# A change to a kernel

A Trainium2 kernel in Tile for eight cores. Each change is traced through the code before it is run; then its result is given, and at the end why.

## The inputs

From the reference program:

~~~python
kernel_name = 'mk_macaron_d1_jaxref_r4_83dea8'
~~~

The reference program's inputs, by name, type and shape, before any split over the cores:

~~~text
L0_attn_x: bfloat16 [4, 512, 512]
L0_attn_qkv_w: bfloat16 [16, 48]
L0_attn_conv_w0: bfloat16 [8, 1, 3, 3]
L0_attn_conv_b0: bfloat16 [8]
L0_attn_conv_w1: bfloat16 [8, 1, 3, 3]
L0_attn_conv_b1: bfloat16 [8]
L0_attn_proj_w: bfloat16 [16, 16]
L0_attn_proj_b: bfloat16 [16]
L0_attn_ln_w: bfloat16 [16]
L0_attn_ln_b: bfloat16 [16]
L0_ffn_w12: bfloat16 [8, 512, 512]
L0_ffn_w3: bfloat16 [8, 512, 256]
L0_ffn_router_w: bfloat16 [8, 512]
L0_ffn_expert_bias: bfloat16 [8]
L0_ffn_sw1: bfloat16 [2048, 512]
L0_ffn_sw2: bfloat16 [2048, 512]
L0_ffn_sw3: bfloat16 [512, 2048]
~~~

## The kernel

This version passes the check below.

~~~python
import concourse.bass as bass
import concourse.tile as tile
from concourse import mybir
from concourse.libnrt import PhysicalAddress, logical_to_physical_core_id
from concourse.kernels.custom_comms.operand import get_peer_info
BF = mybir.dt.bfloat16
F32 = mybir.dt.float32
I32 = mybir.dt.int32
AF = mybir.ActivationFunctionType
OP = mybir.AluOpType
X = mybir.AxisListType.X
ALL = ("core_a", "core_b", "hbm")
GROUP = [list(range(8))]
def input_shard_spec():
    return {
        "L0_attn_x": (("core_a", "core_b"), "hbm", None),
        "L0_ffn_w12": (ALL, None, None),
        "L0_ffn_w3": (ALL, None, None),
        "L0_ffn_sw1": (ALL, None),
        "L0_ffn_sw2": (ALL, None),
        "L0_ffn_sw3": (None, ALL),
    }
def drain(gen):
    for _ in gen:
        pass
def merge(main, side, rate):
    due = 0.0
    for _ in main:
        due += rate
        while due >= 1:
            next(side, None)
            due -= 1
def chain(*gens):
    for g in gens:
        yield from g
def dram(ap, off, dims):
    return bass.AP(ap, off, dims)
def kernel(tc, ins, outs):
    nc = tc.nc
    V, S, G, T = nc.vector, nc.scalar, nc.gpsimd, nc.tensor
    x = ins["L0_attn_x"]
    out = outs[0]
    from contextlib import ExitStack
    ET = mybir.EngineType
    st = ExitStack()
    with st:
        cst = st.enter_context(tc.sbuf_pool(name="cst", bufs=1))
        wk = st.enter_context(tc.sbuf_pool(name="wk", bufs=2))
        hp = st.enter_context(tc.sbuf_pool(name="hp", bufs=3))
        ps = st.enter_context(tc.psum_pool(name="ps", bufs=2))
        ldst = st.enter_context(ExitStack())
        ld = ldst.enter_context(tc.sbuf_pool(name="ld", bufs=1))
        st.enter_context(tc.manual_schedule(engines={ET.PE, ET.DVE, ET.Activation, ET.Pool, ET.SP}))
        mU = [cst.tile([128, 1024], BF, name=f"mU{i}") for i in range(4)]
        mD = [cst.tile([128, 512], BF, name=f"mD{i}") for i in range(4)]
        wG0 = cst.tile([128, 8, 512], BF, name="wG0")
        wU0 = cst.tile([128, 8, 512], BF, name="wU0")
        wU = [None] + [cst.tile([128, 8, 1024], BF, name=f"wU{i}") for i in range(1, 4)]
        wD = [cst.tile([128, 8, 512], BF, name=f"wD{i}") for i in range(4)]
        pairs = [(wG0, mU[0][:, 0:512]), (wU0, mU[0][:, 512:1024]), (wD[0], mD[0][:])]
        for i in range(1, 4):
            pairs += [(wU[i], mU[i][:]), (wD[i], mD[i][:])]
        gather = ExitStack()
        cc = gather.enter_context(tc.collective(replica_groups=GROUP, shared_outs=[w[:] for w, _ in pairs],
                                                sems=len(pairs)))
        def bcast(lo, hi):
            for n in range(lo, hi):
                w, m = pairs[n]
                cc.remote_dma_broadcast_einops(w[:], m, remote_sem=cc.sems[n], repeat="R p f -> S p R f")
        xt = cst.tile([128, 2, 512], BF, name="xt")
        s1n = ld.tile([128, 2, 512], BF, name="s1n")
        s2n = ld.tile([128, 2, 512], BF, name="s2n")
        s3n = ld.tile([128, 4, 256], BF, name="s3n")
        w12n = ld.tile([128, 4, 512], BF, name="w12n")
        w3n = ld.tile([128, 4, 256], BF, name="w3n")
        def load_x(t, eng, hts):
            for ht in hts:
                src = x[0, t * 128:(t + 1) * 128, :].rearrange("(cc q) d -> cc q d", cc=4)
                src = src[:, ht * 8:(ht + 1) * 8, :]
                eng.dma_start(out=xt[ht * 32:(ht + 1) * 32, t, :], in_=src)
        nc.sync.dma_start(out=s1n[:, 0, :], in_=ins["L0_ffn_sw1"][0:128, :])
        nc.scalar.dma_start(out=s2n[:, 0, :], in_=ins["L0_ffn_sw2"][0:128, :])
        load_x(0, nc.sync, (0, 1))
        load_x(1, nc.scalar, (2, 3))
        nc.sync.dma_start(out=s3n[:], in_=ins["L0_ffn_sw3"].rearrange("(k p) h -> p k h", p=128))
        load_x(1, nc.sync, (0, 1))
        nc.sync.dma_start(out=s1n[:, 1, :], in_=ins["L0_ffn_sw1"][128:256, :])
        nc.sync.dma_start(out=s2n[:, 1, :], in_=ins["L0_ffn_sw2"][128:256, :])
        nc.sync.dma_start(out=w12n[:], in_=ins["L0_ffn_w12"][0].rearrange("(c p) d -> p c d", p=128))
        nc.sync.dma_start(out=w3n[:], in_=ins["L0_ffn_w3"][0].rearrange("(k p) h -> p k h", p=128))
        ones = cst.tile([128, 128], BF, name="ones")
        ident = cst.tile([128, 128], BF, name="ident")
        avg = cst.tile([128, 128], BF, name="avg")
        G.memset(ones[:], 1.0)
        G.affine_select(out=ident[:], in_=ones[:], pattern=[[-1, 128]], compare_op=OP.is_equal,
                        fill=0.0, base=0, channel_multiplier=1)
        load_x(0, G, (2, 3))
        mhalf = cst.tile([128, 2], F32, name="mhalf")
        tab = cst.tile([128, 1], F32, name="tab")
        V.memset(tab[:], 0.0)
        V.memset(mhalf[:], -0.5)
        V.memset(avg[:], 1.0 / 128)
        rwT = cst.tile([128, 4, 8], BF, name="rwT")
        rwn = ld.tile([8, 512], BF, name="rwn")
        nc.sync.dma_start(out=rwn[:], in_=ins["L0_ffn_router_w"][:, :])
        ebias = cst.tile([128, 8], BF, name="ebias")
        nc.sync.dma_start(out=ebias[:], in_=dram(ins["L0_ffn_expert_bias"], 0, [[0, 128], [1, 8]]))
        qw = ins["L0_attn_qkv_w"]
        pw = ins["L0_attn_proj_w"]
        wrep = ld.tile([128, 48], BF, name="wrep")
        nc.sync.dma_start(out=wrep[:], in_=dram(qw, 0, [[0, 8], [48, 16], [1, 48]]))
        prep = ld.tile([128, 2, 16], BF, name="prep")
        for b in range(2):
            nc.sync.dma_start(out=prep[:, b, :], in_=dram(pw, b * 128, [[0, 16], [16, 8], [1, 16]]))
        p8 = ld.tile([8, 2, 16], BF, name="p8")
        nc.sync.dma_start(out=p8[:], in_=dram(pw, 0, [[16, 8], [128, 2], [1, 16]]))
        wvT = ld.tile([8, 2, 16], BF, name="wvT")
        for b in range(2):
            nc.sync.dma_start(out=wvT[:, b, :], in_=dram(qw, 32 + b * 8, [[1, 8], [48, 16]]))
        cw = ld.tile([8, 2, 9], BF, name="cw")
        nc.sync.dma_start(out=cw[:, 0, :], in_=dram(ins["L0_attn_conv_w0"], 0, [[9, 8], [1, 9]]))
        nc.sync.dma_start(out=cw[:, 1, :], in_=dram(ins["L0_attn_conv_w1"], 0, [[9, 8], [1, 9]]))
        cb = ld.tile([8, 2, 1], BF, name="cb")
        nc.sync.dma_start(out=cb[:, 0, :], in_=dram(ins["L0_attn_conv_b0"], 0, [[1, 8], [1, 1]]))
        nc.sync.dma_start(out=cb[:, 1, :], in_=dram(ins["L0_attn_conv_b1"], 0, [[1, 8], [1, 1]]))
        pb = ld.tile([128, 16], BF, name="pb")
        lnw = cst.tile([128, 16], BF, name="lnw")
        lnb = cst.tile([128, 16], BF, name="lnb")
        for t_, n_ in ((pb, "proj_b"), (lnw, "ln_w"), (lnb, "ln_b")):
            nc.sync.dma_start(out=t_[:], in_=dram(ins["L0_attn_" + n_], 0, [[0, 128], [1, 16]]))
        def up(i, r, g, k):
            if i == 0:
                return (wG0, wU0)[g][:, r, k * 128:(k + 1) * 128]
            o = (g * 4 + k) * 128
            return wU[i][:, r, o:o + 128]
        def turn_up(i):
            for g in range(2):
                tp = ps.tile([128, 4, 128], BF, name="tp", tag="at", bufs=3)
                for k in range(4):
                    blk = (s1n, s2n)[g][:, i, k * 128:(k + 1) * 128] if i < 2 else \
                        w12n[:, g * 2 + i - 2, k * 128:(k + 1) * 128]
                    T.transpose(tp[:, k, :], blk, ident[:])
                dst = mU[i][:, g * 512:(g + 1) * 512].rearrange("p (n f) -> p n f", n=4)
                (S.copy if g else V.tensor_copy)(out=dst, in_=tp[:])
        def turn_down(i):
            tp = ps.tile([128, 4, 128], BF, name="tp", tag="at", bufs=3)
            for k in range(4):
                o = (i % 2) * 128
                T.transpose(tp[:, k, :], (s3n if i < 2 else w3n)[:, k, o:o + 128], ident[:])
            dst = mD[i][:].rearrange("p (n f) -> p n f", n=4)
            (V.tensor_copy if i % 2 else S.copy)(out=dst, in_=tp[:])
        def transposed(src, nm):
            tp_ = ps.tile([128, 4, 128], BF, name=nm + "tp", tag="at", bufs=3)
            for k in range(4):
                T.transpose(tp_[:, k, :], src[:, k * 128:(k + 1) * 128], ident[:])
            return tp_
        def stats(src, nm):
            bs = wk.tile([128, 6], F32, name=nm + "bs", tag="bs")
            V.bn_stats(out=bs[:], in_=src)
            mv = wk.tile([128, 2], F32, name=nm + "mv", tag="mv")
            V.bn_aggr(out=mv[:], in_=bs[:])
            rs = wk.tile([128, 1], F32, name=nm + "rs", tag="rs")
            V.tensor_scalar(out=rs[:], in0=mv[:, 1:2], scalar1=1e-5, scalar2=None, op0=OP.add)
            G.tensor_tensor(out=rs[:], in0=rs[:], in1=mhalf[:, 0:1], op=OP.pow)
            return mv, rs
        def normalise(src, dst, mv, rs):
            V.tensor_scalar(out=dst, in0=src, scalar1=mv[:, 0:1], scalar2=rs[:], op0=OP.subtract, op1=OP.mult)
        def turned(xn, nm):
            tp_ = transposed(xn, nm)
            xT = wk.tile([128, 4, 128], BF, name=nm + "xT", tag="xT")
            V.tensor_copy(out=xT[:], in_=tp_[:])
            return xT
        def rsqrt(v, nm, n=32):
            y = wk.tile([128, n], F32, name=nm + "ry", tag=f"ry{n}")
            a = wk.tile([128, n], F32, name=nm + "ra", tag=f"ra{n}")
            V.tensor_scalar(out=y[:].bitcast(I32), in0=v[:].bitcast(I32), scalar1=1, scalar2=None,
                            op0=OP.logical_shift_right)
            V.tensor_scalar(out=y[:].bitcast(I32), in0=y[:].bitcast(I32), scalar1=-1, scalar2=0x5f3759df,
                            op0=OP.mult, op1=OP.add)
            for _ in range(2):
                V.tensor_tensor(out=a[:], in0=y[:], in1=y[:], op=OP.mult)
                V.scalar_tensor_tensor(out=a[:], in0=a[:], scalar=-0.5, in1=v[:], op0=OP.mult, op1=OP.mult)
                V.scalar_tensor_tensor(out=y[:], in0=a[:], scalar=1.5, in1=y[:], op0=OP.add, op1=OP.mult)
            return y
        def router(xT, nm, cB):
            lg = ps.tile([128, 8], F32, name=nm + "lg", tag="at", bufs=3)
            for k in range(4):
                T.matmul(lg[:], lhsT=xT[:, k, :], rhs=rwT[:, k, :], start=(k == 0), stop=(k == 3))
            sc = wk.tile([128, 8], F32, name=nm + "sc", tag="sc")
            S.activation(out=sc[:], in_=lg[:], func=AF.Tanh, scale=0.5)
            yield
            V.tensor_scalar(out=sc[:], in0=sc[:], scalar1=0.5, scalar2=0.5, op0=OP.mult, op1=OP.add)
            sel = wk.tile([128, 8], F32, name=nm + "sel", tag="sel")
            V.tensor_tensor(out=sel[:], in0=sc[:], in1=ebias[:], op=OP.add)
            m8 = wk.tile([128, 8], F32, name=nm + "m8", tag="m8")
            V.max(out=m8[:], in_=sel[:])
            sm = wk.tile([128, 1], F32, name=nm + "sm", tag="sm")
            V.scalar_tensor_tensor(out=sel[:], in0=sel[:], scalar=m8[:, 1:2], in1=sc[:], op0=OP.is_ge, op1=OP.mult,
                                   accum_out=sm[:])
            V.tensor_scalar(out=sm[:], in0=sm[:], scalar1=1e-9, scalar2=None, op0=OP.add)
            V.reciprocal(out=sm[:], in_=sm[:])
            comb = wk.tile([128, 8], BF, name=nm + "comb", tag="comb")
            V.tensor_scalar(out=comb[:], in0=sel[:], scalar1=sm[:], scalar2=None, op0=OP.mult)
            yield
            yield
            for half in range(2):
                bp = ps.tile([128, 4, 128], F32, name=nm + "bp", tag="at", bufs=3)
                for e in range(4):
                    T.matmul(bp[:, e, :], lhsT=comb[:, half * 4 + e:half * 4 + e + 1].broadcast_to([128, 128]),
                             rhs=ident[:], start=True, stop=True)
                S.copy(out=cB[:, half * 4:half * 4 + 4, :], in_=bp[:])
                yield
        def new_cB(nm):
            return wk.tile([128, 8, 128], BF, name=nm + "cB", tag="cB")
        def new_acc(nm, w=512):
            return ps.tile([128, w], F32, name=nm + "acc", tag="acc", bufs=2)
        class Tile:
            def __init__(self, nm, xT, cB, acc, keep=None, split=False):
                self.nm, self.xT, self.cB, self.acc, self.keep, self.split = nm, xT, cB, acc, keep, split
                self.n = 0
        def units(f, chunk, qs=range(4)):
            return [(f, chunk, q) for q in qs]
        def ffn(items, lag=2, gate_first=0):
            pend = []
            def down():
                f, i, q, h = pend.pop(0)
                for r2 in range(2):
                    T.matmul(f.acc[:], lhsT=h[:, r2, :], rhs=wD[i][:, 2 * q + r2, 0:f.acc.shape[-1]],
                             start=(f.n == 0), stop=(f.n == 31))
                    f.n += 1
            def half(gu, f, i, q, g):
                for r2 in range(2):
                    for k in range(4):
                        T.matmul(gu[:, r2, g, :], lhsT=up(i, 2 * q + r2, g, k), rhs=f.xT[:, k, :],
                                 start=(k == 0), stop=(k == 3))
            def new_gu(f):
                return ps.tile([128, 2, 2, 128], F32, name=f.nm + "gu", tag="gu", bufs=3)
            early = []
            for f, i, q in items[:gate_first]:
                early.append(new_gu(f))
                half(early[-1], f, i, q, 0)
            for item in items:
                if item is None:
                    while pend:
                        down()
                    continue
                if isinstance(item, int):
                    lag = item
                    continue
                if callable(item):
                    item()
                    continue
                f, i, q = item
                if early:
                    gu = early.pop(0)
                else:
                    gu = new_gu(f)
                    half(gu, f, i, q, 0)
                half(gu, f, i, q, 1)
                sg = hp.tile([128, 2, 128], BF, name=f.nm + "sg", tag="sg")
                S.activation(out=sg[:], in_=gu[:, :, 0, :], func=AF.Silu)
                E = G if f.split else V
                u = gu[:, :, 1, :]
                if f.split:
                    us = hp.tile([128, 2, 128], BF, name=f.nm + "us", tag="us")
                    S.copy(out=us[:], in_=u)
                    u = us[:]
                if i >= 2:
                    E.tensor_tensor(out=sg[:], in0=sg[:], in1=f.cB[:, 2 * q:2 * q + 2, :], op=OP.mult)
                if f.keep is None:
                    h = hp.tile([128, 2, 128], BF, name=f.nm + "h", tag="h", bufs=9)
                else:
                    h = f.keep[i * 4 + q]
                E.tensor_tensor(out=h[:], in0=sg[:], in1=u, op=OP.mult)
                pend.append((f, i, q, h))
                if len(pend) > lag:
                    down()
                yield
            while pend:
                down()
        def attention(t, x1, out_, on_pe):
            nm = f"a{t}"
            y1 = wk.tile([128, 512], BF, name=nm + "y1", tag="y1")
            mv, rs = stats(x1, nm)
            yield
            normalise(x1, y1[:], mv, rs)
            yield
            yield
            tp_ = transposed(y1, nm)
            yT, yM, yP = yts[t]
            for jb in range(4):
                S.copy(out=yT[:, jb, :].rearrange("p (c h k) -> p h c k", c=4, h=4),
                       in_=tp_[:, jb, :].rearrange("p (h c k) -> p h c k", h=4, c=4))
            yb = [y[:].rearrange("p a (c r) -> p (a c) r", c=4) for y in (yM, yT, yP)]
            G.tensor_copy(out=yb[0][:, :, 4:32], in_=yb[1][:, :, 0:28])
            G.tensor_copy(out=yb[2][:, :, 0:28], in_=yb[1][:, :, 4:32])
            yield
            def rows(jb, d):
                return (yM, yT, yP)[d + 1][:, jb, :]
            qkv0 = wk.tile([128, 4, 192], BF, name=nm + "qkv0", tag="qkv0")
            for jh in range(2):
                a0 = ps.tile([128, 2, 192], F32, name=nm + "a0", tag="at", bufs=3)
                for j2 in range(2):
                    T.matmul(a0[:, j2, :], lhsT=rows(jh * 2 + j2, 0), rhs=wa0[:], start=True, stop=True)
                S.copy(out=qkv0[:, jh * 2:jh * 2 + 2, :], in_=a0[:])
            qkv1 = wk.tile([128, 3, 256], BF, name=nm + "qkv1", tag="qkv1")
            for qs in ((0, 1), (2,)):
                a1 = ps.tile([128, len(qs), 256], F32, name=nm + "a1", tag="at", bufs=3)
                for n_, qi in enumerate(qs):
                    for jp in range(2):
                        for b in range(2):
                            T.matmul(a1[:, n_, jp * 128:(jp + 1) * 128], lhsT=wb1[:, qi, b, :],
                                     rhs=rows(2 * jp + b, 0), start=(b == 0), stop=(b == 1))
                S.copy(out=qkv1[:, qs[0]:qs[-1] + 1, :], in_=a1[:])
            yield
            pr0 = wk.tile([128, 4, 8, 8, 8], BF, name=nm + "pr0", tag="pr", bufs=2)
            for jb in range(4):
                V.tensor_tensor(out=pr0[:, jb],
                                in0=qkv0[:, jb, 0:64].rearrange("p (j c) -> p j c", j=8).unsqueeze(2).broadcast_to([128, 8, 8, 8]),
                                in1=qkv0[:, jb, 64:128].rearrange("p (j c) -> p j c", j=8).unsqueeze(1).broadcast_to([128, 8, 8, 8]),
                                op=OP.mult)
                if jb % 2:
                    yield
            def fold(src, n, tag):
                w = src.shape[2] // 2
                o = wk.tile([128, n, w], BF, name=nm + tag, tag=tag)
                V.tensor_tensor(out=o[:], in0=src[:, :, 0:w], in1=src[:, :, w:2 * w], op=OP.add)
                return o
            pr1 = wk.tile([128, 8, 2, 128], BF, name=nm + "pr1", tag="pr", bufs=2)
            q1 = qkv1[:, 0, :].rearrange("p (w i m) -> p w i m", w=8, i=8)
            k1 = qkv1[:, 1, :].rearrange("p (w i m) -> p w i m", w=8, i=8)
            v1 = qkv1[:, 2, :].rearrange("p (w i m) -> p w i m", w=8, i=8)
            s1 = ps.tile([128, 2, 8, 16], F32, name=nm + "s1", tag="at", bufs=3)
            def products(lo, hi):
                for ik in range(lo, hi):
                    V.tensor_tensor(out=pr1[:, ik].rearrange("p a (w i m) -> p (a w) i m", w=4, i=8), in0=q1,
                                    in1=k1[:, :, ik:ik + 1, :].broadcast_to([128, 8, 8, 4]), op=OP.mult)
            def scores(lo, hi):
                for ik in range(lo, hi):
                    for jp in range(2):
                        T.matmul(s1[:, jp, ik, :], lhsT=pr1[:, ik, jp, :], rhs=m16[:], start=True, stop=True)
            sc = [wk.tile([128, 32, 8], F32, name=nm + f"S{b}", tag=f"S{b}", bufs=1) for b in range(2)]
            products(0, 4)
            yield
            products(4, 8)
            yield
            pr0f = pr0[:].rearrange("p a b c d -> p (a b c) d")
            sc0 = sc[0][:]
            if on_pe:
                s0 = ps.tile([128, 32, 8], F32, name=nm + "s0", tag="at", bufs=3)
                for c in range(8):
                    T.matmul(s0[:].rearrange("p j i -> p (j i)"), lhsT=ident[:], rhs=pr0f[:, :, c], start=(c == 0),
                             stop=(c == 7))
                sc0 = s0[:]
                scores(0, 4)
                yield
            else:
                u1 = fold(pr0f, 256, "u1")
                scores(0, 4)
                yield
                u2 = fold(u1, 256, "u2")
                V.tensor_tensor(out=sc[0][:].rearrange("p j i -> p (j i)"), in0=u2[:, :, 0], in1=u2[:, :, 1], op=OP.add)
            scores(4, 8)
            S.copy(out=sc[1][:].rearrange("p (a j) i -> p a j i", a=2), in_=s1[:].rearrange("p a i j -> p a j i"))
            yield
            e = wk.tile([128, 2, 32, 8], BF, name=nm + "e", tag="e", bufs=1)
            df = wk.tile([128, 2, 32, 8], F32, name=nm + "df", tag="df", bufs=1)
            mx = [wk.tile([128, 32], F32, name=nm + f"mx{b}", tag=f"mx{b}") for b in range(2)]
            sm = [wk.tile([128, 32], F32, name=nm + f"sm{b}", tag=f"sm{b}") for b in range(2)]
            def shift(b):
                src = sc[1][:] if b else sc0
                V.tensor_reduce(out=mx[b][:], in_=src, axis=X, op=OP.max)
                V.tensor_tensor(out=df[:, b], in0=src, in1=mx[b][:].unsqueeze(2).broadcast_to([128, 32, 8]),
                                op=OP.subtract)
            def inverse_sum(b):
                V.tensor_reduce(out=sm[b][:], in_=e[:, b], axis=X, op=OP.add)
                V.reciprocal(out=sm[b][:], in_=sm[b][:])
            shift(0)
            S.activation(out=tab[:], in_=tab[:], func=AF.Exp)
            shift(1)
            S.activation(out=e[:], in_=df[:], func=AF.Exp, scale=8 ** -0.5)
            yield
            yield
            av0 = wk.tile([128, 4, 8, 8, 8], BF, name=nm + "av0", tag="pr", bufs=2)
            def weigh(lo, hi):
                for jb in range(lo, hi):
                    V.tensor_tensor(out=av0[:, jb],
                                    in0=w0[:, jb * 8:(jb + 1) * 8, :].unsqueeze(2).broadcast_to([128, 8, 8, 8]),
                                    in1=qkv0[:, jb, 128:192].rearrange("p (c j) -> p c j", c=8).unsqueeze(1).broadcast_to([128, 8, 8, 8]),
                                    op=OP.mult)
            A = wk.tile([128, 256], BF, name=nm + "A", tag="A")
            w0 = e[:, 0]
            inverse_sum(1)
            V.tensor_tensor(out=A[:].rearrange("p (j i) -> p j i", i=8), in0=e[:, 1],
                            in1=sm[1][:].unsqueeze(2).broadcast_to([128, 32, 8]), op=OP.mult)
            yield
            if on_pe:
                A0 = wk.tile([128, 32, 8], BF, name=nm + "A0", tag="A0")
                inverse_sum(0)
                V.tensor_tensor(out=A0[:], in0=e[:, 0], in1=sm[0][:].unsqueeze(2).broadcast_to([128, 32, 8]), op=OP.mult)
                w0 = A0[:]
                yield
                weigh(0, 2)
            else:
                weigh(0, 3)
                yield
                weigh(3, 4)
                yield
            ta = ps.tile([128, 2, 128], BF, name=nm + "ta", tag="at", bufs=3)
            for jp in range(2):
                T.transpose(ta[:, jp, :], A[:, jp * 128:(jp + 1) * 128], ident[:])
            A1T = wk.tile([128, 2, 128], BF, name=nm + "A1T", tag="A1T")
            S.copy(out=A1T[:], in_=ta[:])
            av0f = av0[:].rearrange("p a b c d -> p (a b c) d")
            if on_pe:
                yield
                weigh(2, 4)
            else:
                v_1 = fold(av0f, 256, "u1")
                yield
            bs_ = wk.tile([128, 4, 2, 256], BF, name=nm + "bs_", tag="bs_", bufs=1)
            def spread_A(lo, hi):
                for hf in range(lo, hi):
                    bb = ps.tile([128, 2, 256], F32, name=nm + "bb", tag="at", bufs=3)
                    for i2 in range(2):
                        T.matmul(bb[:, i2, :], lhsT=self8[:, hf * 2 + i2, :], rhs=A1T[:].rearrange("p a b -> p (a b)"),
                                 start=True, stop=True)
                    S.copy(out=bs_[:, hf], in_=bb[:])
            pv = wk.tile([128, 8, 256], BF, name=nm + "pv", tag="pr", bufs=2)
            def mix(lo, hi):
                for ik in range(lo, hi):
                    V.tensor_tensor(out=pv[:, ik, :].rearrange("p (w i m) -> p w i m", w=8, i=8),
                                    in0=bs_[:, ik // 2, ik % 2, :].rearrange("p (w i m) -> p w i m", w=8, i=8),
                                    in1=v1[:, :, ik:ik + 1, :].broadcast_to([128, 8, 8, 4]), op=OP.mult)
            o0T = wk.tile([128, 2, 128], BF, name=nm + "o0T", tag="o0T")
            o1T = wk.tile([128, 2, 128], BF, name=nm + "o1T", tag="o1T")
            if on_pe:
                spread_A(0, 2)
                yield
                t0 = ps.tile([128, 2, 128], F32, name=nm + "t0", tag="at", bufs=3)
                for jp in range(2):
                    for i in range(8):
                        T.matmul(t0[:, jp, :], lhsT=av0f[:, jp * 128:(jp + 1) * 128, i], rhs=ident[:], start=(i == 0),
                                 stop=(i == 7))
                S.copy(out=o0T[:], in_=t0[:])
                mix(0, 4)
                spread_A(2, 4)
                yield
                mix(4, 8)
            else:
                v_2 = fold(v_1, 256, "u2")
                inverse_sum(0)
                spread_A(0, 2)
                yield
                v_3 = wk.tile([128, 32, 8], BF, name=nm + "v3", tag="v3")
                V.tensor_tensor(out=v_3[:].rearrange("p j c -> p (j c)"), in0=v_2[:, :, 0], in1=v_2[:, :, 1], op=OP.add)
                o0 = wk.tile([128, 256], BF, name=nm + "o0", tag="o0")
                V.tensor_tensor(out=o0[:].rearrange("p (j c) -> p j c", c=8), in0=v_3[:],
                                in1=sm[0][:].unsqueeze(2).broadcast_to([128, 32, 8]), op=OP.mult)
                spread_A(2, 4)
                yield
                mix(0, 4)
                yield
                t0 = ps.tile([128, 2, 128], BF, name=nm + "t0", tag="at", bufs=3)
                for jp in range(2):
                    T.transpose(t0[:, jp, :], o0[:, jp * 128:(jp + 1) * 128], ident[:])
                S.copy(out=o0T[:], in_=t0[:])
                mix(4, 8)
            att = ps.tile([128, 32, 16], F32, name=nm + "att", tag="at", bufs=3)
            attf = att[:].rearrange("p j c -> p (j c)")
            T.matmul(att[:], lhsT=avg[:], rhs=bias[:].unsqueeze(1).broadcast_to([128, 32, 16]), start=True, stop=False)
            for jb in range(4):
                for d in range(3):
                    T.matmul(attf[:, jb * 128:(jb + 1) * 128], lhsT=rows(jb, d - 1), rhs=mt[:, d, :],
                             start=False, stop=False)
            yield
            if on_pe:
                o1 = ps.tile([128, 2, 128], F32, name=nm + "o1", tag="at", bufs=3)
                for i in range(8):
                    T.matmul(o1[:].rearrange("p a b -> p (a b)"), lhsT=ident[:], rhs=pv[:, i, :], start=(i == 0),
                             stop=(i == 7))
                S.copy(out=o1T[:], in_=o1[:])
            else:
                w1_ = wk.tile([128, 4, 256], BF, name=nm + "w1_", tag="u1")
                V.tensor_tensor(out=w1_[:], in0=pv[:, 0:4, :], in1=pv[:, 4:8, :], op=OP.add)
                w2_ = wk.tile([128, 2, 256], BF, name=nm + "w2_", tag="u2")
                V.tensor_tensor(out=w2_[:], in0=w1_[:, 0:2, :], in1=w1_[:, 2:4, :], op=OP.add)
                V.tensor_tensor(out=o1T[:].rearrange("p a b -> p (a b)"), in0=w2_[:, 0, :], in1=w2_[:, 1, :], op=OP.add)
            for jp in range(2):
                T.matmul(attf[:, jp * 256:(jp + 1) * 256], lhsT=o0T[:, jp, :], rhs=pj[:, 0, :], start=False, stop=False)
            rsd = ps.tile([128, 32, 16], F32, name=nm + "rsd", tag="at", bufs=3)
            T.matmul(rsd[:], lhsT=avg[:], rhs=lnb[:].unsqueeze(1).broadcast_to([128, 32, 16]), start=True, stop=False)
            for jb in range(4):
                T.matmul(rsd[:, jb * 8:(jb + 1) * 8, :].rearrange("p j c -> p (j c)"), lhsT=rows(jb, 0), rhs=ident[:],
                         start=False, stop=(jb == 3))
            yield
            for jp in range(2):
                T.matmul(attf[:, jp * 256:(jp + 1) * 256], lhsT=o1T[:, jp, :], rhs=pj[:, 1, :], start=False,
                         stop=(jp == 1))
            sq = wk.tile([128, 32, 16], F32, name=nm + "sq", tag="sq", bufs=1)
            S.activation(out=sq[:], in_=att[:], func=AF.Square)
            n1 = wk.tile([128, 32, 16], BF, name=nm + "n1", tag="n1")
            V.tensor_tensor(out=n1[:], in0=att[:], in1=lnw[:].unsqueeze(1).broadcast_to([128, 32, 16]), op=OP.mult)
            yield
            vs = wk.tile([128, 32], F32, name=nm + "vs", tag="vs")
            V.tensor_reduce(out=vs[:], in_=sq[:], axis=X, op=OP.add)
            V.tensor_scalar(out=vs[:], in0=vs[:], scalar1=1.0 / 16, scalar2=1e-5, op0=OP.mult, op1=OP.add)
            vs = rsqrt(vs, nm)
            V.tensor_tensor(out=n1[:], in0=n1[:], in1=vs[:].unsqueeze(2).broadcast_to([128, 32, 16]), op=OP.mult)
            z = wk.tile([128, 16, 32], BF, name=nm + "z", tag="z")
            V.tensor_tensor(out=z[:].rearrange("p c j -> p j c"), in0=n1[:], in1=rsd[:], op=OP.add)
            zd = nc.dram_tensor(f"zd{t}", [16, 128, 32], BF)
            nc.sync.dma_start(out=zd[:, :, :].rearrange("c r j -> r c j"), in_=z[:])
            nc.sync.dma_start(out=out_[:], in_=zd[:, :, :].rearrange("c (k r) j -> (c k) (r j)", k=8))
            yield
        im8 = cst.tile([128, 8], F32, name="im8")
        self8 = cst.tile([128, 8, 128], BF, name="self8")
        wa0 = cst.tile([128, 192], BF, name="wa0")
        wb1 = cst.tile([128, 3, 2, 128], BF, name="wb1")
        pj = cst.tile([128, 2, 256], BF, name="pj")
        bias = cst.tile([128, 16], BF, name="bias")
        mt = cst.tile([128, 3, 128], BF, name="mt")
        yts = []
        for t in range(2):
            y3 = [cst.tile([128, 4, 128], BF, name=f"y{n}{t}") for n in "TMP"]
            V.memset(y3[1][:].rearrange("p a (c r) -> p (a c) r", c=4)[:, :, 0:4], 0.0)
            V.memset(y3[2][:].rearrange("p a (c r) -> p (a c) r", c=4)[:, :, 28:32], 0.0)
            yts.append(y3)
        V.memset(wb1[:], 0.0)
        def setup_router():
            tpr = ps.tile([128, 4, 8], BF, name="tpr", tag="at", bufs=3)
            for k in range(4):
                T.transpose(tpr[:, k, :], rwn[:, k * 128:(k + 1) * 128], ident[0:8, 0:8])
            V.tensor_copy(out=rwT[:], in_=tpr[:])
            yield
        def setup_attention():
            V.tensor_reduce(out=im8[:], in_=ident[:].rearrange("p (j i) -> p i j", j=16), axis=X, op=OP.add)
            for i in range(8):
                V.tensor_scalar(out=self8[:, i, :].rearrange("p (j c) -> p j c", j=16),
                                in0=m16[:].unsqueeze(2).broadcast_to([128, 16, 8]),
                                scalar1=im8[:, i:i + 1], scalar2=None, op0=OP.mult)
            yield
            def centre(name, src, n, pp):
                mu = ld.tile([pp, n], F32, name=name + "mu")
                V.tensor_reduce(out=mu[:], in_=src, axis=X, op=OP.add)
                V.tensor_scalar(out=mu[:], in0=mu[:], scalar1=1.0 / 16, scalar2=None, op0=OP.mult)
                o = ld.tile([pp, n, 16], F32, name=name)
                V.tensor_tensor(out=o[:], in0=src, in1=mu[:].unsqueeze(2).broadcast_to([pp, n, 16]), op=OP.subtract)
                return o
            yield
            prc = centre("prc", prep[:], 2, 128)
            p8c = centre("p8c", p8[:], 2, 8)
            pbc = centre("pbc", pb[:].unsqueeze(1), 1, 128)
            yield
            j8 = mj[0][:].unsqueeze(2).broadcast_to([128, 8, 8])
            for qi in range(2):
                V.tensor_tensor(out=wa0[:, qi * 64:(qi + 1) * 64].rearrange("p (j c) -> p j c", j=8),
                                in0=wrep[:, qi * 16:qi * 16 + 8].unsqueeze(1).broadcast_to([128, 8, 8]),
                                in1=j8, op=OP.mult)
            V.tensor_tensor(out=wa0[:, 128:192].rearrange("p (c j) -> p c j", c=8),
                            in0=wrep[:, 32:40].unsqueeze(2).broadcast_to([128, 8, 8]),
                            in1=mj[0][:].unsqueeze(1).broadcast_to([128, 8, 8]), op=OP.mult)
            yield
            for qi in range(3):
                for b in range(2):
                    V.tensor_tensor(out=wb1[:, qi, b, b * 64:(b + 1) * 64].rearrange("p (j c) -> p j c", j=8),
                                    in0=wrep[:, qi * 16 + 8:qi * 16 + 16].unsqueeze(1).broadcast_to([128, 8, 8]),
                                    in1=j8, op=OP.mult)
            yield
            for b in range(2):
                V.tensor_tensor(out=pj[:, b, :].rearrange("p (j c) -> p j c", j=16),
                                in0=prc[:, b, :].unsqueeze(1).broadcast_to([128, 16, 16]),
                                in1=m16[:].unsqueeze(2).broadcast_to([128, 16, 16]), op=OP.mult)
            yield
            p8b = ld.tile([8, 2, 16], BF, name="p8b")
            V.tensor_copy(out=p8b[:], in_=p8c[:])
            gl = ld.tile([8, 6, 128], BF, name="gl")
            gps = ps.tile([128, 7, 16], F32, name="gps", tag="at", bufs=3)
            cwf = ld.tile([8, 2, 9], F32, name="cwf")
            V.tensor_copy(out=cwf[:], in_=cw[:])
            for b in range(2):
                for d in range(3):
                    wcol = cwf[:, b, 3 + d:4 + d] if b == 0 else cwf[:, b, d * 3 + 1:d * 3 + 2]
                    V.tensor_scalar(out=gl[:, b * 3 + d, :].rearrange("p (j c) -> p j c", j=8),
                                    in0=wvT[:, b, :].unsqueeze(1).broadcast_to([8, 8, 16]),
                                    scalar1=wcol, scalar2=None, op0=OP.mult)
            cbl = [ld.tile([8, 128], BF, name=f"cbl{b}") for b in range(2)]
            for b in range(2):
                V.tensor_copy(out=cbl[b][:], in_=cb[:, b, :].broadcast_to([8, 128]))
            yield
            yield
            for n in range(6):
                T.matmul(gps[:, n, :], lhsT=gl[:, n, :], rhs=p8b[:, n // 3, :], start=True, stop=True)
            for b in range(2):
                T.matmul(gps[:, 6, :], lhsT=cbl[b][:], rhs=p8b[:, b, :], start=(b == 0), stop=(b == 1))
            yield
            yield
            V.tensor_tensor(out=bias[:], in0=gps[:, 6, :], in1=pbc[:, 0, :], op=OP.add)
            gsb = ld.tile([128, 6, 16], F32, name="gsb")
            V.tensor_copy(out=gsb[:], in_=gps[:, 0:6, :])
            mtf = ld.tile([128, 4, 128], F32, name="mtf")
            def spread(o, g, m):
                V.tensor_tensor(out=o.rearrange("p (j c) -> p j c", j=8),
                                in0=g.unsqueeze(1).broadcast_to([128, 8, 16]),
                                in1=m[:].unsqueeze(2).broadcast_to([128, 8, 16]), op=OP.mult)
            yield
            for d in range(3):
                spread(mtf[:, d, :], gsb[:, d, :], mj[d - 1])
            spread(mtf[:, 3, :], gsb[:, 4, :], mj[0])
            yield
            spread(mt[:, 0, :], gsb[:, 3, :], mj[0])
            spread(mt[:, 2, :], gsb[:, 5, :], mj[0])
            V.tensor_tensor(out=mtf[:, 0, :], in0=mtf[:, 0, :], in1=mtf[:, 1, :], op=OP.add)
            V.tensor_tensor(out=mtf[:, 2, :], in0=mtf[:, 2, :], in1=mtf[:, 3, :], op=OP.add)
            V.tensor_tensor(out=mt[:, 1, :], in0=mtf[:, 0, :], in1=mtf[:, 2, :], op=OP.add)
        turn_up(0)
        bcast(0, 2)
        def block_mask(name, n, w, shift):
            m = cst.tile([128, n], BF, name=name)
            G.affine_select(out=m[:], in_=ones[:, 0:n], pattern=[[-w, n]], compare_op=OP.is_ge,
                            fill=0.0, base=-shift, channel_multiplier=1)
            G.affine_select(out=m[:], in_=m[:], pattern=[[w, n]], compare_op=OP.is_ge,
                            fill=0.0, base=w - 1 + shift, channel_multiplier=-1)
            return m
        mj = {d: block_mask(f"mj{d + 1}", 8, 16, 16 * d) for d in (-1, 0, 1)}
        m16 = block_mask("m16", 16, 8, 0)
        xT = []
        xn0 = []
        for t in range(2):
            mv, rs = stats(xt[:, t, :], f"f{t}")
            xn0.append(wk.tile([128, 512], BF, name=f"f{t}xn", tag="xn"))
            normalise(xt[:, t, :], xn0[t][:], mv, rs)
            xT.append(turned(xn0[t], f"f{t}"))
            if t == 0:
                turn_down(0)
                bcast(2, 3)
        turn_up(1)
        turn_down(1)
        bcast(3, 4)
        bcast(4, 5)
        def arrive(lo, hi):
            for n in range(lo, hi):
                cc.wait_inc(cc.sems[n], 16, acquire=[pairs[n][0][:]])
        arrive(0, 5)
        def expert_pieces():
            for i in (2, 3):
                turn_up(i)
                turn_down(i)
            bcast(5, 9)
            arrive(5, 9)
            gather.close()
        f1 = [Tile(f"f{t}", xT[t], new_cB(f"f{t}"), new_acc(f"f{t}")) for t in range(2)]
        setup = chain(setup_router(), router(xT[0], "f0", f1[0].cB), setup_attention(), router(xT[1], "f1", f1[1].cB))
        begin = ffn(units(f1[0], 0) + units(f1[1], 0) + [None, 2, expert_pieces] +
                    units(f1[0], 1) + units(f1[1], 1, (0, 1, 2)) + units(f1[0], 2) + units(f1[0], 3) +
                    units(f1[1], 1, (3,)) + [None], lag=7, gate_first=3)
        for _ in range(6):
            next(begin)
        merge(begin, setup, 1.5)
        drain(setup)
        ldst.close()
        late = st.enter_context(tc.sbuf_pool(name="late", bufs=1))
        xres = late.tile([128, 2, 512], BF, name="xres")
        x1b = [late.tile([128, 512], BF, name=f"x1b{t}") for t in range(2)]
        def send(t):
            with tc.collective(replica_groups=GROUP, shared_outs=[xres[:]], sems=1, stream=f"pair{t}") as cc:
                (sem,) = cc.sems
                for arm in tc.SwitchCoreId([mybir.EngineType.Pool], n=256):
                    rank = arm.logical % 8
                    base = arm.logical - rank
                    h = rank % 2
                    tr = []
                    for d in range(2):
                        phys = logical_to_physical_core_id(base + (rank - h) + d, arm.node_id_4)
                        peer = PhysicalAddress.from_phys(phys, node_id=arm.node_id_4)
                        info = get_peer_info(arm.pa, peer)
                        for tau in range(2):
                            q = d * 2 + tau
                            tr.append(bass.RemoteDMATransfer(
                                dma_engine_mask=info.peer_dma_mask & (0xF << (4 * q)),
                                srcs=[x1b[t][q * 32:(q + 1) * 32, :]],
                                dsts=[bass.Dst(xres[(h * 2 + t) * 32:(h * 2 + t + 1) * 32, tau, :],
                                               rid=info.peer_routing_id, pnc=info.peer_pid, write_sem=sem.sem)],
                            ))
                    cc.remote_dma_fused(tr)
                cc.wait_inc(sem, 16, acquire=[xres[:]])
        def finish_ffn1(t):
            V.scalar_tensor_tensor(out=x1b[t][:], in0=f1[t].acc[:], scalar=0.5, in1=xt[:, t, :], op0=OP.mult, op1=OP.add)
            if t == 0:
                next(att0)
            send(t)
        zT = [late.tile([128, 512], BF, name=f"zT{t}") for t in range(2)]
        att0 = attention(0, x1b[0][:], zT[0], True)
        finish_ffn1(0)
        f1[1].split = True
        merge(ffn(units(f1[1], 2) + units(f1[1], 3)), att0, 2)
        finish_ffn1(1)
        drain(att0)
        dp = st.enter_context(tc.tile_pool(name="dp", bufs=1, space=bass.MemoryType.DRAM))
        gath = [dp.tile([8, 128, 512], BF, name="gath0")] + [dp.tile([8, 128, 256], BF, name=f"gath1{n}") for n in "ab"]
        ot = [late.tile([128, 512], BF, name="ot0")] + [late.tile([128, 256], BF, name=f"ot1{n}") for n in "ab"]
        keep = [late.tile([128, 2, 128], BF, name=f"keep{n}") for n in range(16)]
        x2 = [late.tile([128, 512], F32, name=f"x2{t}") for t in range(2)]
        def second(t):
            V.tensor_tensor(out=x2[t][:], in0=xres[:, t, :], in1=zT[t][:], op=OP.add)
            mv, rs = stats(x2[t][:], f"g{t}")
            xn = wk.tile([128, 512], BF, name=f"g{t}xn", tag="xn")
            normalise(x2[t][:], xn[:], mv, rs)
            return turned(xn, f"g{t}")
        def collect(parts, tiles):
            with tc.collective(replica_groups=GROUP, shared_outs=[gath[n][:] for n in parts], sems=len(parts),
                               stream=f"out{parts[0]}") as cc:
                for m, n in enumerate(parts):
                    tiles[m]()
                    cc.remote_dma_broadcast_einops(gath[n][:], ot[n][:], remote_sem=cc.sems[m],
                                                   repeat="R p f -> S R p f")
                for m, n in enumerate(parts):
                    cc.wait_inc(cc.sems[m], 16, acquire=[gath[n][:]])
        def store(n, engs):
            t = min(n, 1)
            cols = (slice(0, 512), slice(0, 256), slice(256, 512))[n]
            for r in range(8):
                b, h = r // 2, r % 2
                dst = out[b, :, cols].rearrange("(c r) d -> c r d", c=16)[:, 16 * h + 8 * t:16 * h + 8 * t + 8, :]
                engs[r % len(engs)].dma_start(out=dst, in_=gath[n][r, :, :])
        def residual(n, ac, t, lo, hi):
            V.scalar_tensor_tensor(out=ot[n][:], in0=ac[:], scalar=0.5, in1=x2[t][:, lo:hi], op0=OP.mult, op1=OP.add)
        att1 = attention(1, x1b[1][:], zT[1], False)
        for _ in range(4):
            next(att1)
        xT0 = second(0)
        g0 = Tile("g0", xT0, new_cB("g0"), new_acc("g0"), split=True)
        side = chain(router(xT0, "g0", g0.cB), att1)
        merge(ffn([x for i in range(4) for x in units(g0, i)]), side, 1.8)
        drain(side)
        xT1 = second(1)
        collect([0], [lambda: residual(0, g0.acc, 0, 0, 512)])
        store(0, [nc.sync])
        g1 = Tile("g1", xT1, new_cB("g1"), new_acc("g1", 256), keep=keep)
        merge(ffn([x for i in range(4) for x in units(g1, i)]), router(xT1, "g1", g1.cB), 1)
        ac1 = g1.acc
        ac2 = new_acc("g1b", 256)
        def rest():
            for n in range(32):
                i, r = n // 8, n % 8
                T.matmul(ac2[:], lhsT=keep[n // 2][:, n % 2, :], rhs=wD[i][:, r, 256:512],
                         start=(n == 0), stop=(n == 31))
            residual(2, ac2, 1, 256, 512)
        collect([1, 2], [lambda: residual(1, ac1, 1, 0, 256), rest])
        store(1, [nc.sync, nc.scalar])
        store(2, [nc.gpsimd, nc.sync, nc.scalar])
~~~

## The check

Each version is built for the chip and then run in the instruction-level simulator with its race detector on. The run must end, and the outputs must be finite and agree with the reference within bounds. A version can fail by a data race, a semaphore race, a deadlock, NaN or inf, wrong values, a read of memory that it has not written, or a refusal by the build. The simulator fills memory that was never written with NaN and refuses most reads of bytes that still belong to an earlier tile. Tile gives a tile its slot at its first write; tiles of one tag take their slots in the order in which the code first writes them, while other ready work may be reordered; a deadlock over slots is found when the kernel is built.

## Change 1, to the kernel above

~~~diff
--- before.py
+++ after.py
@@ -51,8 +51,8 @@
         ldst = st.enter_context(ExitStack())
         ld = ldst.enter_context(tc.sbuf_pool(name="ld", bufs=1))
         st.enter_context(tc.manual_schedule(engines={ET.PE, ET.DVE, ET.Activation, ET.Pool, ET.SP}))
-        mU = [cst.tile([128, 1024], BF, name=f"mU{i}") for i in range(4)]
-        mD = [cst.tile([128, 512], BF, name=f"mD{i}") for i in range(4)]
+        mU = [ld.tile([128, 1024], BF, name=f"mU{i}") for i in range(4)]
+        mD = [ld.tile([128, 512], BF, name=f"mD{i}") for i in range(4)]
         wG0 = cst.tile([128, 8, 512], BF, name="wG0")
         wU0 = cst.tile([128, 8, 512], BF, name="wU0")
         wU = [None] + [cst.tile([128, 8, 1024], BF, name=f"wU{i}") for i in range(1, 4)]
@@ -125,8 +125,10 @@
         nc.sync.dma_start(out=cb[:, 1, :], in_=dram(ins["L0_attn_conv_b1"], 0, [[1, 8], [1, 1]]))
         pb = ld.tile([128, 16], BF, name="pb")
         lnw = cst.tile([128, 16], BF, name="lnw")
-        lnb = cst.tile([128, 16], BF, name="lnb")
-        for t_, n_ in ((pb, "proj_b"), (lnw, "ln_w"), (lnb, "ln_b")):
+        lnb = cst.tile([128, 1], BF, name="lnb")
+        nc.sync.dma_start(out=lnb[:], in_=dram(ins["L0_attn_ln_b"], 0, [[1, 16], [0, 8], [1, 1]]))
+        lnbf = cst.tile([128, 1], F32, name="lnbf")
+        for t_, n_ in ((pb, "proj_b"), (lnw, "ln_w")):
             nc.sync.dma_start(out=t_[:], in_=dram(ins["L0_attn_" + n_], 0, [[0, 128], [1, 16]]))
         def up(i, r, g, k):
             if i == 0:
@@ -489,10 +491,9 @@
             for jp in range(2):
                 T.matmul(attf[:, jp * 256:(jp + 1) * 256], lhsT=o0T[:, jp, :], rhs=pj[:, 0, :], start=False, stop=False)
             rsd = ps.tile([128, 32, 16], F32, name=nm + "rsd", tag="at", bufs=3)
-            T.matmul(rsd[:], lhsT=avg[:], rhs=lnb[:].unsqueeze(1).broadcast_to([128, 32, 16]), start=True, stop=False)
             for jb in range(4):
                 T.matmul(rsd[:, jb * 8:(jb + 1) * 8, :].rearrange("p j c -> p (j c)"), lhsT=rows(jb, 0), rhs=ident[:],
-                         start=False, stop=(jb == 3))
+                         start=(jb == 0), stop=(jb == 3))
             yield
             for jp in range(2):
                 T.matmul(attf[:, jp * 256:(jp + 1) * 256], lhsT=o1T[:, jp, :], rhs=pj[:, 1, :], start=False,
@@ -540,6 +541,7 @@
                                 in0=m16[:].unsqueeze(2).broadcast_to([128, 16, 8]),
                                 scalar1=im8[:, i:i + 1], scalar2=None, op0=OP.mult)
             yield
+            V.tensor_copy(out=lnbf[:], in_=lnb[:])
             def centre(name, src, n, pp):
                 mu = ld.tile([pp, n], F32, name=name + "mu")
                 V.tensor_reduce(out=mu[:], in_=src, axis=X, op=OP.add)
@@ -651,7 +653,8 @@
             gather.close()
         f1 = [Tile(f"f{t}", xT[t], new_cB(f"f{t}"), new_acc(f"f{t}")) for t in range(2)]
         setup = chain(setup_router(), router(xT[0], "f0", f1[0].cB), setup_attention(), router(xT[1], "f1", f1[1].cB))
-        begin = ffn(units(f1[0], 0) + units(f1[1], 0) + [None, 2, expert_pieces] +
+        begin = ffn(units(f1[0], 0) + units(f1[1], 0, (0, 1)) + [expert_pieces] +
+                    units(f1[1], 0, (2, 3)) + [None, 2] +
                     units(f1[0], 1) + units(f1[1], 1, (0, 1, 2)) + units(f1[0], 2) + units(f1[0], 3) +
                     units(f1[1], 1, (3,)) + [None], lag=7, gate_first=3)
         for _ in range(6):
@@ -695,57 +698,70 @@
         f1[1].split = True
         merge(ffn(units(f1[1], 2) + units(f1[1], 3)), att0, 2)
         finish_ffn1(1)
-        drain(att0)
+        att1 = attention(1, x1b[1][:], zT[1], False)
+        for _ in att0:
+            next(att1)
+        for _ in range(5):
+            next(att1)
+        cols = [(0, 0, 512), (1, 0, 256), (1, 256, 384), (1, 384, 512)]
         dp = st.enter_context(tc.tile_pool(name="dp", bufs=1, space=bass.MemoryType.DRAM))
-        gath = [dp.tile([8, 128, 512], BF, name="gath0")] + [dp.tile([8, 128, 256], BF, name=f"gath1{n}") for n in "ab"]
-        ot = [late.tile([128, 512], BF, name="ot0")] + [late.tile([128, 256], BF, name=f"ot1{n}") for n in "ab"]
+        gath = [dp.tile([128, 8, 512], BF, name="gath0")]
+        gath += [late.tile([128, 8, hi - lo], BF, name=f"gath{n}") for n, (_, lo, hi) in enumerate(cols) if n]
+        for g in gath[1:]:
+            G.memset(g[:], 0.0)
+        ot = [late.tile([128, hi - lo], BF, name=f"ot{n}") for n, (_, lo, hi) in enumerate(cols)]
         keep = [late.tile([128, 2, 128], BF, name=f"keep{n}") for n in range(16)]
         x2 = [late.tile([128, 512], F32, name=f"x2{t}") for t in range(2)]
         def second(t):
-            V.tensor_tensor(out=x2[t][:], in0=xres[:, t, :], in1=zT[t][:], op=OP.add)
+            V.scalar_tensor_tensor(out=x2[t][:], in0=xres[:, t, :], scalar=lnbf[:, 0:1], in1=zT[t][:], op0=OP.add, op1=OP.add)
             mv, rs = stats(x2[t][:], f"g{t}")
             xn = wk.tile([128, 512], BF, name=f"g{t}xn", tag="xn")
             normalise(x2[t][:], xn[:], mv, rs)
             return turned(xn, f"g{t}")
-        def collect(parts, tiles):
-            with tc.collective(replica_groups=GROUP, shared_outs=[gath[n][:] for n in parts], sems=len(parts),
-                               stream=f"out{parts[0]}") as cc:
-                for m, n in enumerate(parts):
-                    tiles[m]()
-                    cc.remote_dma_broadcast_einops(gath[n][:], ot[n][:], remote_sem=cc.sems[m],
-                                                   repeat="R p f -> S R p f")
-                for m, n in enumerate(parts):
-                    cc.wait_inc(cc.sems[m], 16, acquire=[gath[n][:]])
+        def collect(n):
+            with tc.collective(replica_groups=GROUP, shared_outs=[gath[n][:]], sems=1, stream=f"out{n}") as cc:
+                (sem,) = cc.sems
+                for arm in tc.SwitchCoreId([mybir.EngineType.Pool], n=256):
+                    rank = arm.logical % 8
+                    phys = logical_to_physical_core_id(arm.logical - rank, arm.node_id_4)
+                    peer = PhysicalAddress.from_phys(phys, node_id=arm.node_id_4)
+                    info = get_peer_info(arm.pa, peer)
+                    cc.remote_dma_fused([bass.RemoteDMATransfer(
+                        dma_engine_mask=info.peer_dma_mask & 0xFFFF,
+                        srcs=[ot[n][:]],
+                        dsts=[bass.Dst(gath[n][:, rank, :], rid=info.peer_routing_id, pnc=info.peer_pid,
+                                       write_sem=sem.sem)])])
+                    if rank == 0:
+                        cc.wait_inc(sem, 128, acquire=[gath[n][:]])
         def store(n, engs):
-            t = min(n, 1)
-            cols = (slice(0, 512), slice(0, 256), slice(256, 512))[n]
+            t, lo, hi = cols[n]
             for r in range(8):
                 b, h = r // 2, r % 2
-                dst = out[b, :, cols].rearrange("(c r) d -> c r d", c=16)[:, 16 * h + 8 * t:16 * h + 8 * t + 8, :]
-                engs[r % len(engs)].dma_start(out=dst, in_=gath[n][r, :, :])
-        def residual(n, ac, t, lo, hi):
+                dst = out[b, :, lo:hi].rearrange("(c r) d -> c r d", c=16)[:, 16 * h + 8 * t:16 * h + 8 * t + 8, :]
+                engs[r % len(engs)].dma_start(out=dst, in_=gath[n][:, r, :])
+        def residual(n, ac):
+            t, lo, hi = cols[n]
             V.scalar_tensor_tensor(out=ot[n][:], in0=ac[:], scalar=0.5, in1=x2[t][:, lo:hi], op0=OP.mult, op1=OP.add)
-        att1 = attention(1, x1b[1][:], zT[1], False)
-        for _ in range(4):
-            next(att1)
         xT0 = second(0)
         g0 = Tile("g0", xT0, new_cB("g0"), new_acc("g0"), split=True)
         side = chain(router(xT0, "g0", g0.cB), att1)
         merge(ffn([x for i in range(4) for x in units(g0, i)]), side, 1.8)
         drain(side)
         xT1 = second(1)
-        collect([0], [lambda: residual(0, g0.acc, 0, 0, 512)])
+        residual(0, g0.acc)
+        collect(0)
         store(0, [nc.sync])
         g1 = Tile("g1", xT1, new_cB("g1"), new_acc("g1", 256), keep=keep)
         merge(ffn([x for i in range(4) for x in units(g1, i)]), router(xT1, "g1", g1.cB), 1)
-        ac1 = g1.acc
-        ac2 = new_acc("g1b", 256)
-        def rest():
+        residual(1, g1.acc)
+        collect(1)
+        for m in (2, 3):
+            _, lo, hi = cols[m]
+            ac = new_acc(f"g1{m}", hi - lo)
             for n in range(32):
                 i, r = n // 8, n % 8
-                T.matmul(ac2[:], lhsT=keep[n // 2][:, n % 2, :], rhs=wD[i][:, r, 256:512],
-                         start=(n == 0), stop=(n == 31))
-            residual(2, ac2, 1, 256, 512)
-        collect([1, 2], [lambda: residual(1, ac1, 1, 0, 256), rest])
-        store(1, [nc.sync, nc.scalar])
-        store(2, [nc.gpsimd, nc.sync, nc.scalar])
+                T.matmul(ac[:], lhsT=keep[n // 2][:, n % 2, :], rhs=wD[i][:, r, lo:hi], start=(n == 0), stop=(n == 31))
+            residual(m, ac)
+            collect(m)
+            store(m - 1, [nc.sync, nc.scalar])
+        store(3, [nc.sync, nc.scalar])
~~~

### Trace

1. The diff, hunk by hunk:
 - mU (4 x 2 KiB per partition) and mD (4 x 1 KiB) move from `cst` to `ld`, which closes at `ldst.close()`.
 - `lnb` becomes [128,1], with an fp32 copy `lnbf`.
 - `rsd` loses its seeding matmul; `start=(jb == 0)`.
 - `V.tensor_copy(out=lnbf[:], in_=lnb[:])` is added in `setup_attention`.
 - `expert_pieces` moves two units earlier, with 6 entries pending.
 - att1 starts while att0 drains, then takes five more steps.
 - `gath` becomes one DRAM tile and three SBUF tiles with memsets. `collect` sends to rank 0 only and waits for 128. The last 256 columns split into two of 128.

2. Space. `cst` falls by 12 KiB and `ld` grows by 12 KiB. `late` grows by the three gath tiles: 8*256*2 + 2*(8*128*2) = 8 KiB; `ot` keeps its 2 KiB total. `late` was 2+2+2+2+8+4 = 20 KiB and is now 28; `ld` was below 20 KiB (12 KiB of weights plus small tiles). The old peak was about cst+20; the new one is about cst-12+max(32,28), no higher. Space closes.

3. Do the broadcasts still read mU when `late` takes its bytes? They are issued in the `bcast` calls, all before `gather.close()`, and `ldst.close()` comes after `drain(setup)`. `arrive` counts arrivals at this core, which does not prove that this core's sends have finished reading. The sends are nevertheless traced readers of mU, and a tile's release depends on all its accessors. The local completion handling inside the collective is not printed. On the visible rule, reuse is ordered.

4. The LayerNorm bias. The source `[[1, 16], [0, 8], [1, 1]]` gives partition c*8+k the value ln_b[c]. zT is loaded as `"c (k r) j -> (c k) (r j)"`, also partition c*8+k. xres uses (h*2+t)*32 + cc*8 + q, the same 16 by 8 order. Adding ln_b[c] to x2 therefore replaces the old seed. `lnbf` is written in `setup_attention`, drained before `second(0)`; an fp32 [128,1] scalar with bf16 tensors in SBUF is legal for VectorE.

5. `rsd` without a seed: four matmuls write columns 0-127, 128-255, 256-383 and 384-511 of one 2 KiB bank. Only jb=0 has start. The Trainium skill's PSUM page says that such a start clears the bits of the whole bank in the quadrants written, and that later matmuls overwrite where bits are clear. Columns are disjoint, so jb=1..3 overwrite. Values hold.

6. `expert_pieces`. Six `next(begin)` calls produce f1[0] q0-3 and f1[1] q0-1; the seventh step, first in `merge`, runs it. pend holds 6 `h` tiles of 9 slots. Its transposes take `at` slots, all of whose earlier users have been evacuated by emitted copies; `setup` has not begun, so no `gps` or `lg` is open. Then units 7 and 8 run, the eighth popping one down, and `[None, 2]` flushes. The most `h` alive is 8. Chunk 2 weights have arrived before use. No cycle.

7. att0 yields. Its steps end at 1-3 (stats and normalise), 4 (transpose), 5 (qkv), 6-7, 8-9, 10, 11, 12-13, 14, 15, 16, 17, 18, 19 (att), 20 (o1, rsd), 21, 22 (z). One next in `finish_ffn1(0)` and 16 in the merge leave it at 17. The loop then gives five pairs, taking att1 to 5; five more take it to 10. There are enough yields in att1, so no StopIteration.

8. Slots in the overlap. att1 step 4 writes `tp_` after att0 step 21, when att has been read by Square and n1 and o1 has been copied. rsd is read by z in step 22, before att1 step 5. att0's pv was read in step 20 and att1's pr0 comes at step 6, so tag `pr` is free. `qkv0`, `yT` and `y1` have a second copy; bufs=1 tags `e`, `df` and `bs_` are not reached until att0 has ended.

9. att1 pauses at step 10 with `s1` half written, holding one of three `at` slots. Then `second(0)` needs one slot, and the g0 router needs `lg` and two `bp`. Does a fourth tile have to take the slot of s1? If slots were a strict ring, `bp` would wait for s1, whose `scores(4, 8)` follows the router in `chain`. Tile allocates from a free pool, and `tp_` and `lg` have emitted readers, so a slot besides s1's is available. This closes on the allocator's rule.

10. Collection count. In `send`, 2 senders x 2 transfers x 4 engines match `wait_inc(sem, 16, ...)`: one increment per engine in the mask. With mask `0xFFFF`, 8 senders x 16 give 128, matching `wait_inc(sem, 128, ...)`. Each sender writes `gath[n][:, rank, :]`, disjoint slices. Each collect has its own semaphore. Peer masks for distant cores are not printed.

11. On ranks 1 to 7 nothing arrives, but `store` still runs. The SBUF gath tiles were zeroed by `G.memset`, before the collectives that share them. `gath[0]` in DRAM has no memset, so those ranks copy never-written DRAM to their `out`. Whether those ranks' outputs are compared is not printed. Rank 0 has every slice, ordered by the acquire. This remains the weakest place.

12. Tail. `acc` has two slots: g12 takes the slot freed by residual(0), g13 one freed by residual(1) or residual(2), each emitted earlier. rhs is `wD[i][:, r, 256:384]`, then 384:512; lhsT is [128,128]. `keep` is fully written by the g1 units. The stores take `gath[n][:, r, :]`, 128 rows against a 16 x 8 destination, matching partition order.

13. Weighing. Nothing certain fails. The riskiest access is the non-zero ranks' read of `gath[0]`; next come the reuse of mU and the open s1. The release rule closes the second and the free pool the third; for rank 0 the first is closed by `cc.wait_inc(sem, 128, acquire=[gath[n][:]])`. The forecast is a pass, with doubt over what is compared on the other ranks.

Verdict before the run: it passes the check (chance of passing: 66 in 100).

### Result

The version produced NaN or inf.

~~~text
concourse.bass_interp.WorkerFailure: Worker process crashed during simulation: 3 (exit code 1), 6 (exit code 1)
Worker 3 raised bass_rust.NonfiniteError: gath0_2081 has 65536 nan elements, 100%
(The other workers' errors are in this exception's `raised`, and on stderr.)
~~~

## Trying a fix

Step 11 names this fault: `store(0, [nc.sync])` also runs where no peer sends. The 65536 elements reported for `gath0` by worker 3 are one 128 x 512 slice, wholly unwritten. A zero fill like that of the SBUF `gath` tiles must precede `collect(0)`.

~~~diff
--- before.py
+++ after.py
@@ -710,4 +710,6 @@
         for g in gath[1:]:
             G.memset(g[:], 0.0)
+        for lo in (0, 256):
+            nc.sync.dma_start(out=gath[0][:, :, lo:lo + 256], in_=gath[1][:])
         ot = [late.tile([128, hi - lo], BF, name=f"ot{n}") for n, (_, lo, hi) in enumerate(cols)]
         keep = [late.tile([128, 2, 128], BF, name=f"keep{n}") for n in range(16)]
~~~

Two DMAs copy the zeroed `gath[1]` over both 256-column halves of `gath[0]`, so every rank's store reads written bytes. No SBUF is added. The fill is a traced local access before the collective, as the existing memsets are, so remote slices should land after it on rank 0. The remaining doubts are whether zeros on the other ranks' outputs are accepted, and a second fault later in the tail. Chance of passing: 75 in 100.

The patched version deadlocked.

~~~text
concourse.bass_interp.DeadlockException: Deadlock detected!
 Core 0 deadlocked waiting for Sem103 (collective_2_88), sem=112 is_ge 144 in instruction I-10715
 Core 0 deadlocked waiting for Sem115 (DMAHW2_88), sem=64 is_ge 80 in instruction I-11244
~~~

### A second try, on top of the first

The run shows the first fault gone: no NaN is reported, and a deadlock that it hid now shows. Core 0 waits for `Sem103 (collective_2_88)` to reach 144 and holds 112. The announced `wait_inc(sem, 128, ...)` is likely the wanted 144 less 16 from an earlier use, so 96 of 128 arrived. `DMAHW2_88` at 64 of 80 likely waits for a store behind it. `collect` counts 8 senders x 16 engines, but `info.peer_dma_mask & 0xFFFF` only caps a mask; it likely leaves fewer engines for distant peers, such as four senders with 8 (64 + 32 = 96). Step 10 left those masks open. The count must not depend on mask width. Taking two set bits per sender gives 8 x 2 = 16, and all `collect` calls share the lines.

~~~diff
--- before.py
+++ after.py
@@ -729,11 +729,14 @@
                     peer = PhysicalAddress.from_phys(phys, node_id=arm.node_id_4)
                     info = get_peer_info(arm.pa, peer)
+                    mask = info.peer_dma_mask & 0xFFFF
+                    low = mask & -mask
+                    mask = mask ^ low
                     cc.remote_dma_fused([bass.RemoteDMATransfer(
-                        dma_engine_mask=info.peer_dma_mask & 0xFFFF,
+                        dma_engine_mask=low | (mask & -mask),
                         srcs=[ot[n][:]],
                         dsts=[bass.Dst(gath[n][:, rank, :], rid=info.peer_routing_id, pnc=info.peer_pid,
                                        write_sem=sem.sem)])])
                     if rank == 0:
-                        cc.wait_inc(sem, 128, acquire=[gath[n][:]])
+                        cc.wait_inc(sem, 16, acquire=[gath[n][:]])
         def store(n, engs):
             t, lo, hi = cols[n]
~~~

Any mask with at least two set bits now yields two increments per sender, so rank 0 reaches 16 and the stores behind it can go on. Each of the two engines carries 64 of 128 rows and signals after its own data. The risks are that the missing 32 came from two silent senders rather than narrow masks, and that the zeros on other ranks are compared. The arithmetic fits narrow masks. Chance of passing: 66 in 100.

The patched version passed the check.

The pass shows that every sender signals, which rules out two silent ones, and that written zeros end the NaN; it was not run on a chip. Both faults are cured, at the price of a zero fill on every core and of all but two engines per sender. Narrow masks were a guess at unprinted code, which the pass fits but does not measure; so were "64 of 128 rows" per engine. "The count must not depend on mask width" is too strong: a count that sums the mask bits would also do.

## Why change 1 failed

Two rules decide the case.

The first is the check's own: memory never written is NaN. Before the change, the broadcast filled `gath[0]` on every core ahead of its store. In the change only rank 0's arm announces a count. For ranks 1 to 7 the join pads theirs, so their stores go ahead. With the fill in place these cores store zeros, so likely only rank 0's result counts.

The second is about counts: each engine that takes part in a send raises the semaphore once, and an announced count is waited for in full by this core's later reads and writes of the acquired buffer and at the kernel's end. A total that the senders cannot reach is therefore a deadlock. The broadcast had kept this safe, since each sender adds 2 whatever its peer. The masks themselves were never printed, so narrow masks remain only the likely reason for the shortfall.

On a chip the unwritten reads would only copy leftover bytes on cores whose result is likely unused, so only the checker objects to them. The short count is different: it is a wait that the program itself executes.

The trace in hindsight. Step 11 reached the first fault and left it open: "Whether those ranks' outputs are compared is not printed." Comparison was not needed. The check as stated already fails a version for NaN or for a read of memory it has not written, and every core runs `store`. Step 13's "Nothing certain fails" therefore contradicts step 11, and closing the first risk "for rank 0" left seven cores open.

Step 10 let the second fault through. It took 128 as proved because 8 senders x 16 "match" the wait, although the comparison with `send` covers only a pair of cores and the step itself adds that distant masks are not printed. The run after the first try stopped 32 short of its count. The patched version asks each sender for two increments and passes, so 128 was the wrong total. Step 13 does not list this risk at all.

The recounted space sums and the 22 yields hold.

To carry over. When a broadcast to all cores becomes a send to one, list for every core who writes the landing buffer before the code that reads it; each core that still runs the read needs a written buffer, even if its output is unused. Then derive the awaited count from what each sender really signals, not from the widest mask.
